# A change to a kernel

A Trainium2 kernel in raw Bass. Each change is traced through the code before it is run; then its result is given, and at the end why.

## The inputs

The reference program's inputs, by name, type and shape:

~~~text
L0_attn_x: float32 [4, 1024, 128]
L0_attn_w_qkv: float32 [128, 384]
L0_attn_b_qkv: float32 [384]
L0_attn_w_out: float32 [128, 128]
L0_attn_b_out: float32 [128]
L0_attn_w1_rpe: float32 [1, 32]
L0_attn_b1_rpe: float32 [32]
L0_attn_w2_rpe: float32 [32, 16]
L0_attn_b2_rpe: float32 [16]
L0_ffn_router_w: float32 [8, 128]
L0_ffn_w_gate: float32 [8, 128, 256]
L0_ffn_w_up: float32 [8, 128, 256]
L0_ffn_w_down: float32 [8, 256, 128]
~~~

## The kernel

This version passes the check below. Parts that the changes do not touch are left out, as marked.

~~~python
import concourse.bass as bass
from concourse import mybir
from contextlib import ExitStack
FP32 = mybir.dt.float32
BF16 = mybir.dt.bfloat16
U32 = mybir.dt.uint32
ALU = mybir.AluOpType
ACT = mybir.ActivationFunctionType
AX = mybir.AxisListType
BATCH, SEQ, DM = 4, 1024, 128
HEADS, DH = 16, 8
RPE = 32
EXPERTS, HID = 8, 256
P = 128
TILES = BATCH * SEQ // P
CH = SEQ // P
GROUPS = TILES // 4
PLANES = 3
# ... lines 19 to 24 stand in the diff
STEPS = UNITS * CH
LEAD = 12
LAG = 3
NORM_AT, SHIFT_AT, COPY_AT = 4, 6, 7
ADDED = (0, 4)
HALVED = (2,)
BODY = 8 * CH
FIRST = 24
TURNS = (STEPS - FIRST - LEAD) // BODY
LOOP_END = FIRST + TURNS * BODY
# ... lines 35 to 48 left out
def wait_apart(engine, semaphore, value, passed):
    engine.wait_ge(semaphore, value)
    engine.sem_inc(passed, 1)
def build(nc, x, w_qkv, b_qkv, w_out, b_out, w1, b1, w2, b2, router_w, w_gate, w_up, w_down, rel_log, out):
    q_planes = nc.dram_tensor("q_planes", [BATCH, HEADS, PLANES * DH, SEQ], BF16).ap()
    k_planes = nc.dram_tensor("k_planes", [BATCH, HEADS, (2 * PLANES - 1) * DH, SEQ], BF16).ap()
    bias_rows = nc.dram_tensor("bias_rows", [2, HEADS, NREL], FP32).ap()
    with ExitStack() as ctx:
        def sb(name, shape, dt=FP32):
            return ctx.enter_context(nc.sbuf_tensor(name, shape, dt))
        xall = sb("xall", [P, TILES, DM])
        vall = sb("vall", [P, TILES, DM])
        oall = sb("oall", [P, TILES, DM])
        wg = sb("wg", [P, EXPERTS, HID])
        wu = sb("wu", [P, EXPERTS, HID])
        wd = sb("wd", [P, EXPERTS, 2, DM])
        wout = sb("wout", [P, DM])
        bout = sb("bout", [P, DM])
        wr = sb("wr", [P, EXPERTS])
        ident = sb("ident", [P, P])
        identb = sb("identb", [P, P], BF16)
# ... lines 70 to 95 stand in the diff
        bq = sb("bq", [P, 1])
        bk = sb("bk", [P, 1])
        bv = sb("bv", [P, DM])
        rel = sb("rel", [RPE, NREL])
        hid = sb("hid", [RPE, NREL])
        w1c = sb("w1c", [RPE, 1])
# ... lines 102 to 125 stand in the diff
        hidden_ready = sem("hidden_ready")
        bias_ps = sem("bias_ps")
        bias_chain = sem("bias_chain")
        bias_ready = sem("bias_ready")
        ebias_ready = sem("ebias_ready")
        bias_stored = sem("bias_stored")
        xn_ready = sem("xn_ready")
# ... lines 133 to 145 stand in the diff
                sp.dma_start(rel[:, :], rel_log.partition_broadcast(RPE)).then_inc(small_loaded, 16)
                for dst, src in ((w1c, w1.rearrange("a j -> j a")), (b1c, b1.rearrange("(j a) -> j a", a=1)),
                                 (w2s, w2), (b2c, b2.rearrange("(h a) -> h a", a=1)),
                                 (wqkv, w_qkv), (bq, b_qkv[0:DM].rearrange("(c a) -> c a", a=1)),
                                 (bk, b_qkv[DM:2 * DM].rearrange("(c a) -> c a", a=1)),
                                 (bv, b_qkv[2 * DM:3 * DM].partition_broadcast(P))):
                    sp.dma_start(dst[:, :], src).then_inc(small_loaded, 16)
                for dst, src in ((wout[:, :], w_out), (bout[:, :], b_out.partition_broadcast(P)),
                                 (wr[:, :], router_w), (wg[:, :, :], w_gate.rearrange("e d h -> d e h")),
                                 (wu[:, :, :], w_up.rearrange("e d h -> d e h")),
# ... lines 156 to 174 stand in the diff
            def _(pool):
                pool.memset(ident[:, :], 0.0).then_inc(const_ready, 1)
                pool.memset(identb[:, :], 0.0).then_inc(const_ready, 1)
                pool.memset(minus_half[:, :], -0.5).then_inc(const_ready, 1)
                pool.iota(iota8[:, :], pattern=[[1, EXPERTS]], base=0, channel_multiplier=0,
                          allow_small_or_imprecise_dtypes=True).then_inc(const_ready, 1)
                pool.memset(mirror[:, :], 0.0).then_inc(const_ready, 1)
                pool.wait_ge(const_ready, 5)
                for m in (ident, identb):
                    pool.affine_select(out=m[:, :], in_=m[:, :], compare_op=ALU.not_equal, fill=1.0, base=0,
# ... lines 185 to 252 stand in the diff
                        last = nc.vector.tensor_scalar(
# ... lines 254 to 293 stand in the diff
                for i in range(4):
# ... lines 295 to 334 stand in the diff
        max_ps = [ps[:, 2 * i:2 * i + 2, :].rearrange("p a b -> p (a b)") for i in range(2)]
        exp_ps = [ps[:, 4 + h, :] for h in range(2)]
# ... lines 337 to 345 stand in the diff
        norm_ps = sem("norm_ps")
        pv_done = sem("pv_done")
        max_done = sem("max_done")
        shifts_high = sem("shifts_high")
        shifts_ready = sem("shifts_ready")
        bias_added = sem("bias_added")
        recip_done = sem("recip_done")
        dve_waits = sem("dve_waits2")
        norm_done = sem("norm_done")
        shift_copied = sem("shift_copied")
# ... lines 356 to 359 left out
        def count_steps(r, i, more=0):
            return i * BODY + (r + more)
        def count_halves(r, i, more):
            return i * (2 * BODY) + (2 * r + more)
        def count_units(r, i, more=0, per=1):
            return i * (BODY // CH * per) + (r // CH + more) * per
        def run_steps(engine, step):
            for g in range(-LEAD, FIRST):
                step(g, 0, g)
            with engine.Fori(0, TURNS) as i:
                for r in range(FIRST, FIRST + BODY):
                    step(r, i, r)
            for g in range(LOOP_END, STEPS + CH):
                step(g, 0, g)
        def added_halves(k):
            return 2 if k in ADDED else 1 if k in HALVED else 0
        added_before = [sum(added_halves(c) for c in range(k)) for k in range(CH + 1)]
        multiplied_before = [sum(1 for c in range(k) if c not in ADDED) for k in range(CH + 1)]
# ... lines 378 to 407 stand in the diff
                    for u in range(8, 16):
                        unit(u, i)
            @block.gpsimd
            def _(pool):
                def step(r, i, g):
                    k, turn = r % CH, r // (BATCH * CH) % 2
                    if not exists("exp", g) or k in ADDED:
                        return
                    if r % (BATCH * CH) == min(set(range(CH)) - set(ADDED)):
                        pool.wait_ge(mul_tab_loaded[turn], i * 16 + (r // (2 * BATCH * CH) + 1) * 16)
                    pool.wait_ge(exp_done, count_halves(r, i, 2))
                    here = slice(512, SEQ) if k in HALVED else slice(0, SEQ)
                    pool.tensor_tensor(prob[k][:, here], prob[k][:, here], mul_tab[turn][:, k * P:k * P + SEQ][:, here],
                                       ALU.mult).then_inc(bias_multiplied, 1)
                run_steps(pool, step)
            @block.scalar
            def _(act):
                def step(r, i, g):
                    k, u = r % CH, r // CH
                    if k == COPY_AT and exists("shift", g - k + SHIFT_AT):
                        act.wait_ge(shift_ps, count_units(r, i, 2))
                        nc.scalar.copy(qst[(u + 1) % 4][ROWS:KROWS, :], shift_rows[(u + 1) % 2])\
                          .then_inc(shift_copied, 1)
                    if exists("exp", g) and k == 0:
                        if u >= 2:
                            act.wait_ge(pv_done, count_units(r, i, -1, CH))
                        b, h8 = u % BATCH, i * (2 * DH) + u // BATCH * DH
                        nc.scalar.copy(vst[u % 2][:, :, 0:DH], vall[:, b * CH:(b + 1) * CH, bass.ds(h8, DH)])\
                          .then_inc(v_staged, 1)
                    if exists("exp", g):
                        if r >= CH:
                            act.wait_ge(pv_done, count_steps(r, i, 1 - CH))
                        for h in range(2):
                            if h < added_halves(k):
                                act.wait_ge(bias_added, count_units(r, i, 0, added_before[CH])
                                            + (added_before[k] + h + 1))
                            else:
                                act.wait_ge(exp_scores, count_halves(r, i, h + 1))
                            nc.scalar.activation(prob[k][:, h * 512:(h + 1) * 512], exp_ps[h], ACT.Exp)\
                              .then_inc(exp_done, 1)
                    if k == LAG and u >= 1 and exists("norm", g - k + NORM_AT):
                        act.wait_ge(pv_done, count_units(r, i, 0, CH))
                        if u >= 3:
                            act.wait_ge(norm_ps, count_units(r, i, -2))
                        nc.scalar.copy(ot_sb[(u - 1) % 2][:, :], ot_ps[(u - 1) % 2]).then_inc(ot_copied, 1)
                run_steps(act, step)
            @block.vector
            def _(dve):
                def step(r, i, g):
                    k, u = r % CH, r // CH
                    if exists("exp", g):
                        turn = r // (BATCH * CH) % 2
                        for h in range(added_halves(k)):
                            at = k * P + h * 512
                            dve.wait_ge(exp_scores, count_halves(r, i, h + 1))
                            nc.vector.tensor_tensor(exp_ps[h], exp_ps[h], bias_tab[turn][:, at:at + 512], ALU.add)\
                              .then_inc(bias_added, 1)
                    if exists("max", g):
                        a = r + LEAD
                        ka, ua, turn = a % CH, a // CH, a // (BATCH * CH) % 2
                        if a % (BATCH * CH) == 0:
                            dve.wait_ge(bias_tab_loaded[turn], i * 16 + (a // (2 * BATCH * CH) + 1) * 16)
                        if ka == 0 and ua >= 2:
                            dve.wait_ge(shifts_ready, count_units(a, i, -1))
                        wait_apart(dve, max_scores, count_steps(a, i, 1), dve_waits)
                        nc.vector.tensor_tensor_reduce(
                            out=max_ps[k % 2], in0=max_ps[k % 2],
                            in1=bias_tab[turn][:, ka * P:ka * P + SEQ], scale=1.0,
                            scalar=-3.0e38, op0=ALU.add, op1=ALU.max,
                            accum_out=row_max[ua % 2][:, ka:ka + 1]).then_inc(max_done, 1)
                    if exists("max", g) and ka == CH - 1:
                        dve.wait_ge(max_done, count_steps(a, i, 1))
                        if ua >= 1:
                            dve.wait_ge(shift_ps, count_units(a, i))
                        nc.vector.tensor_scalar(shifts[:, 0:CH * SHIFT_ROWS:SHIFT_ROWS + 1], row_max[ua % 2][:, :],
                                                -1.0, None, ALU.mult).then_inc(shifts_high, 1)
                        dve.wait_ge(shifts_high, count_units(a, i, 1))
                        nc.vector.scalar_tensor_tensor(shifts[:, CH:CH * SHIFT_ROWS:SHIFT_ROWS + 1],
                                                       row_max[ua % 2][:, :], -1.0,
                                                       shifts[:, 0:CH * SHIFT_ROWS:SHIFT_ROWS + 1],
                                                       ALU.mult, ALU.subtract).then_inc(shifts_ready, 1)
                    if exists("norm", g):
                        dve.wait_ge(norm_ps, count_units(r, i))
                        o = norm_in[(u - 1) % 2].rearrange("p (i j c) -> p i j c", i=2, j=4)
                        nc.vector.reciprocal(rden[u % 2][:, :, :], o[:, :, :, DH]).then_inc(recip_done, 1)
                        dve.wait_ge(recip_done, count_units(r, i))
                        b, h8 = (u - 1) % BATCH, i * (2 * DH) + (u - 1) // BATCH * DH
                        dst = oall[:, b * CH:(b + 1) * CH, bass.ds(h8, DH)].rearrange("p (j i) d -> p i j d", j=4)
                        nc.vector.tensor_tensor(dst, o[:, :, :, 0:DH],
                                                rden[u % 2][:, :, :].unsqueeze(3).to_broadcast([P, 2, 4, DH]), ALU.mult)\
                          .then_inc(norm_done, 1)
                run_steps(dve, step)
                dve.wait_ge(norm_done, UNITS)
            @block.tensor
            def _(pe):
                def step(r, i, g):
                    k, u = r % CH, r // CH
                    if exists("max", g):
                        a = r + LEAD
                        ka, ua = a % CH, a // CH
                        if ka == 0:
                            pe.wait_ge(qk_loaded[ua % 4], i * (2 * 96) + (ua // 4 + 1) * 96)
                        if g + LEAD >= 2:
                            pe.wait_ge(max_done, count_steps(a, i, -1))
                        q, kk, dst = qst[ua % 4], kst[ua % 4], max_ps[k % 2]
                        for c in range(2):
                            last = nc.tensor.matmul(dst[:, c * 512:(c + 1) * 512], q[0:ROWS, ka * P:(ka + 1) * P],
                                                    kk[0:ROWS, c * 512:(c + 1) * 512], start=True, stop=True)
                        last.then_inc(max_scores, 1)
                    if exists("exp", g):
                        if k == 0:
                            pe.wait_ge(shift_copied, count_units(r, i, 1))
                        for h in range(2):
                            if g >= 1:
                                pe.wait_ge(exp_done, count_halves(r, i, h - 1))
                            nc.tensor.matmul(exp_ps[h], kst[u % 4][0:KROWS, k * P:(k + 1) * P],
                                             qst[u % 4][0:KROWS, h * 512:(h + 1) * 512], start=True, stop=True)\
                              .then_inc(exp_scores, 1)
                    if exists("pv", g):
# ... lines 527 to 535 left out
                        for j in range(4):
                            last = nc.tensor.matmul(ot_ps[uc % 2][32 * j:32 * j + 32, :], vst[uc % 2][:, kc, :],
# ... lines 538 to 540 left out
                    if exists("norm", g):
                        pe.wait_ge(ot_copied, count_units(r, i))
                        for c in range(2):
                            last = nc.tensor.transpose(norm_in[(u - 1) % 2][:, c * P:(c + 1) * P],
                                                       ot_sb[(u - 1) % 2][:, c * P:(c + 1) * P], ident[:, :])
                        last.then_inc(norm_ps, 1)
                    if exists("shift", g):
# ... lines 548 to 550 left out
                        for c in range(CH):
                            last = nc.tensor.transpose(shift_rows[(u + 1) % 2][:, c * P:(c + 1) * P],
                                                       shifts[:, c * SHIFT_ROWS:(c + 1) * SHIFT_ROWS], identb[:, :])
                        last.then_inc(shift_ps, 1)
                run_steps(pe, step)
def finish(nc, out, xall, oall, wg, wu, wd, wout, bout, wr, ident, iota8, minus_half, ps):
    out_t = out.rearrange("b (c p) d -> p (b c) d", p=P)
    with ExitStack() as ctx:
        def sb(name, shape, dt=FP32):
            return ctx.enter_context(nc.sbuf_tensor(name, shape, dt))
        def sem(name):
            return ctx.enter_context(nc.semaphore(name))
# ... lines 563 to 565 left out
        stats = sb("stats2", [P, 4, 6])
        mv = sb("mv2", [P, 4, 2])
        rstd = sb("rstd2", [P, 4])
        xn = sb("xn2", [P, 4, DM])
        xt = [sb(f"xt{i}", [P, 512]) for i in range(2)]
# ... lines 571 to 573 left out
        at = sb("at", [P, 4, 2])
# ... lines 575 to 591 left out
        rstd_ready = sem("rstd_ready2")
        xn_ready = sem("xn_ready2")
        xt_ps = sem("xt_ps2")
        xt_ready = sem("xt_ready2")
# ... lines 596 to 601 left out
        pool_waits = sem("pool_waits3")
# ... lines 603 to 625 left out
        def known(j, least):
            return not isinstance(j, int) or j >= least
        with nc.Block() as block:
            @block.sync
            def _(sp):
                def store(j, t):
                    sp.wait_ge(added, j * EXPERTS + EXPERTS)
                    sp.dma_start(out_t[:, bass.ds(j * 4, 4), :], y[t][:, :, :]).then_inc(stored[t], 16)
# ... lines 634 to 636 left out
                for t in range(2):
                    sp.wait_ge(stored[t], GROUPS // 2 * 16)
            @block.gpsimd
            def _(pool):
                with pool.Fori(0, GROUPS) as j:
                    wait_apart(pool, var_ready, j + 1, pool_waits)
                    pool.tensor_scalar(rstd[:, :], mv[:, :, 1], 1e-5, None, ALU.add).then_inc(pow_chain, 1)
                    pool.wait_ge(pow_chain, j + 1)
                    pool.tensor_tensor(rstd[:, :], rstd[:, :], minus_half[:, 0:4], ALU.pow).then_inc(rstd_ready, 1)
            @block.scalar
            def _(act):
                def front(n, j, t):
                    if n == 0:
                        if known(j, 1):
                            act.wait_ge(o_t_ps, j)
                        nc.scalar.copy(o_in[:, :, :], oall[:, bass.ds(j * 4, 4), :]).then_inc(o_staged, 1)
                    if n == 1:
# ... lines 654 to 656 left out
                        nc.scalar.copy(o_t[:, :], side_ps[0]).then_inc(o_t_ready, 1)
                    if n == 2:
                        act.wait_ge(xt_ps, j + 1)
                        nc.scalar.copy(xt[t][:, :], side_ps[0]).then_inc(xt_ready, 1)
# ... lines 661 to 672 left out
            def _(dve):
                def front(n, j, t):
                    base = j * CHAIN
                    if n == 1:
# ... lines 677 to 682 left out
                        nc.vector.tensor_tensor(y[t][:, :, :], side_ps[1].rearrange("p (q c) -> p q c", q=4),
                                                xall[:, bass.ds(j * 4, 4), :], ALU.add).then_inc(chain, 1)
# ... lines 685 to 696 left out
                    if n == 2:
                        dve.wait_ge(var_ready, j + 1)
                        dve.wait_ge(rstd_ready, j + 1)
# ... lines 700 to 703 left out
                    if n == 3:
# ... lines 705 to 716 left out
                        nc.vector.tensor_copy(at[:, :, :], top_at[:, :, 0:2]).then_inc(chain, 1)
                        dve.wait_ge(sig_ready, j + 1)
                        nc.vector.tensor_tensor(total[:, :], sig[:, :, 0], sig[:, :, 1], ALU.add).then_inc(chain, 1)
                        dve.wait_ge(chain, base + 7)
                        nc.vector.tensor_scalar(total[:, :], total[:, :], 1e-10, None, ALU.add).then_inc(chain, 1)
# ... lines 722 to 768 left out
            def _(pe):
                def front(n, j, t):
                    if n == 0:
                        pe.wait_ge(o_staged, j + 1)
                        if known(j, 1):
                            pe.wait_ge(xt_ready, j)
# ... lines 775 to 785 left out
                    if n == 2:
# ... lines 787 to 789 left out
                        last.then_inc(xt_ps, 1)
                    if n == 3:
                        pe.wait_ge(xt_ready, j + 1)
# ... lines 793 to 809 left out
                def expert(e, j, t):
                    if e == 0:
                        pe.wait_ge(xt_ready, j + 1)
# ... lines 813 to 828 left out
def kernel(**inputs):
# ... lines 830 to 834 left out
    rel = _np.minimum(_np.arange(1 - SEQ, SEQ + 1, dtype=_np.float32), SEQ - 1)
# ... lines 836 to 852 left out
~~~

## The check

Each version is built for the chip and then run in the instruction-level simulator with its race detector on. The run must end, and the outputs must be finite and agree with the reference within bounds. A version can fail by a data race, a semaphore race, a deadlock, NaN or inf, wrong values, a read of memory that it has not written, or a refusal by the build. The simulator fills memory that was never written with NaN and refuses most reads of bytes that still belong to an earlier tile.

## Change 1, to the kernel above

~~~diff
--- before.py
+++ after.py
@@ -19,6 +19,7 @@
 ROWS = 96
 SHIFT_ROWS = 2 * CH
 KROWS = ROWS + SHIFT_ROWS
+PLANE_WORDS = PLANES * TILES * P
 TABW = SEQ + SEQ - P
 NREL = 2 * SEQ
 UNITS = HEADS * BATCH
@@ -70,26 +71,41 @@
         mirror = sb("mirror", [P, P])
         iota8 = sb("iota8", [P, EXPERTS])
         minus_half = sb("minus_half", [P, TILES])
-        area = sb("area", [P, 8 * SEQ + 4 * TABW])
+        area = sb("area", [P, PLANE_WORDS + 2 * TABW])
         ps = ctx.enter_context(nc.psum_tensor("ps", [P, 8, 512], FP32))
         qst = [sb(f"qst{i}", [P, SEQ], BF16) for i in range(4)]
         kst = [sb(f"kst{i}", [P, SEQ], BF16) for i in range(4)]
         vst = [sb(f"vst{i}", [P, CH, 32]) for i in range(2)]
         shifts = sb("shifts", [P, CH * SHIFT_ROWS], BF16)
+        tabs = [[area[:, at + i * TABW:at + (i + 1) * TABW] for i in range(2)] for at in (PLANE_WORDS, CH * SEQ)]
+        tabs_loaded = [[ctx.enter_context(nc.semaphore(f"tab{i}_{n}_loaded")) for n in range(2)] for i in range(2)]
+        qk_loaded = [ctx.enter_context(nc.semaphore(f"qk_loaded{i}")) for i in range(4)]
+        def load_tabs(sp, h, turn):
+            for n in range(2):
+                at = bias_rows[n, h, 0:TABW]
+                sp.dma_start(tabs[turn][n], bass.AP(at.tensor, at.offset, [[1, P], [1, TABW]]))\
+                  .then_inc(tabs_loaded[turn][n], 16)
+        def load_operands(sp, head, b, buf):
+            for n in range(PLANES):
+                rows = slice(n * PLANES * DH, (n + 1) * PLANES * DH)
+                sp.dma_start(qst[buf][rows, :], q_planes[b, head, :, :]).then_inc(qk_loaded[buf], 16)
+                sp.dma_start(kst[buf][rows, :], k_planes[b, head, n * DH:(n + PLANES) * DH, :])\
+                  .then_inc(qk_loaded[buf], 16)
         prepare(nc, x, w_qkv, b_qkv, w_out, b_out, w1, b1, w2, b2, router_w, w_gate, w_up, w_down, rel_log,
                 q_planes, k_planes, bias_rows, xall, vall, wg, wu, wd, wout, bout, wr, ident, identb, mirror, iota8,
-                minus_half, area, ps, qst, kst, vst, shifts)
-        attend(nc, q_planes, k_planes, bias_rows, vall, oall, ident, identb, area, ps, qst, kst, vst, shifts)
+                minus_half, area, ps, qst, kst, vst, shifts, load_tabs, load_operands)
+        attend(nc, vall, oall, ident, identb, area, tabs, tabs_loaded, qk_loaded, ps, qst, kst, vst, shifts,
+               load_tabs, load_operands)
         finish(nc, out, xall, oall, wg, wu, wd, wout, bout, wr, ident, iota8, minus_half, ps)
 def prepare(nc, x, w_qkv, b_qkv, w_out, b_out, w1, b1, w2, b2, router_w, w_gate, w_up, w_down, rel_log,
             q_planes, k_planes, bias_rows, xall, vall, wg, wu, wd, wout, bout, wr, ident, identb, mirror, iota8,
-            minus_half, area, ps, qst, kst, vst, shifts):
+            minus_half, area, ps, qst, kst, vst, shifts, load_tabs, load_operands):
     with ExitStack() as ctx:
         def sb(name, shape, dt=FP32):
             return ctx.enter_context(nc.sbuf_tensor(name, shape, dt))
         def sem(name):
             return ctx.enter_context(nc.semaphore(name))
-        half = PLANES * TILES * P // 2
+        half = PLANE_WORDS // 2
         qp = area[:, 0:half].bitcast(BF16).rearrange("p (j t) -> p j t", j=PLANES)
         kp = area[:, half:2 * half].bitcast(BF16).rearrange("p (j t) -> p j t", j=PLANES)
         wqkv = sb("wqkv", [P, 3 * DM])
@@ -102,24 +118,25 @@
         b1c = sb("b1c", [RPE, 1])
         w2s = sb("w2s", [RPE, HEADS])
         b2c = sb("b2c", [HEADS, 1])
-        bias = sb("bias", [HEADS, NREL])
-        ebias = sb("ebias", [HEADS, NREL])
+        bias = rel[0:HEADS, :]
+        ebias = hid[0:HEADS, :]
         bmax = sb("bmax", [HEADS, 1])
         stats = sb("stats", [P, TILES, 6])
         mv = sb("mv", [P, TILES, 2])
         rstd = sb("rstd", [P, TILES])
         xn = sb("xn", [P, 4, DM])
-        xt = sb("xt", [P, 512])
-        xt_rev = sb("xt_rev", [P, 512])
+        xt = [sb(f"xt_q{i}", [P, 512]) for i in range(2)]
+        xt_rev = [sb(f"xt_rev{i}", [P, 512]) for i in range(2)]
         qf = sb("qf", [P, 512])
         kf = sb("kf", [P, 512])
-        kr = sb("kr", [P, 512])
+        kr = [sb(f"kr{i}", [P, 512]) for i in range(2)]
         qr = sb("qr", [P, 512])
-        x_loaded = sem("x_loaded")
+        x_loaded = [sem(f"x_loaded{b}") for b in range(BATCH)]
         small_loaded = sem("small_loaded")
         weights_loaded = sem("weights_loaded")
         const_ready = sem("const_ready")
         v_zeroed = sem("v_zeroed")
+        operands_cleared = sem("operands_cleared")
         stats_ready = sem("stats_ready")
         aggr_ready = sem("aggr_ready")
         rstd_ready = sem("rstd_ready")
@@ -133,13 +150,34 @@
         xt_ps = sem("xt_ps")
         xt_ready = sem("xt_ready")
         qkv_ps = sem("qkv_ps")
-        kf_ready = sem("kf_ready")
+        k_first = sem("k_first")
+        k_rest = sem("k_rest")
+        k_second = sem("k_second")
+        k_split = sem("k_split")
+        q_scaled = sem("q_scaled")
+        q_first = sem("q_first")
+        q_rest = sem("q_rest")
+        q_second = sem("q_second")
+        q_split = sem("q_split")
         v_ready = sem("v_ready")
-        split = sem("split")
-        ksplit = sem("ksplit")
         planes_stored = sem("planes_stored")
         pool_waits = sem("pool_waits1")
-        xt_bank, q_bank, k_bank, v_bank, xt_rev_bank = (ps[:, i, :] for i in range(5))
+        xt_bank, xt_rev_bank = ps[:, 0, :], ps[:, 1, :]
+        q_bank, k_bank, v_bank = ([ps[:, 2 + 3 * t + n, :] for t in range(2)] for n in range(3))
+        def tokens(j):
+            return bass.ds(j * 512, 512)
+        def tokens_rev(j, t):
+            return bass.ds((j + (1 - 2 * t)) * 512, 512)
+        def run_pairs(engine, step):
+            for t in range(2):
+                step(t, t)
+            with engine.Fori(1, BATCH - 1) as b:
+                for t in range(2):
+                    step(b * 2 + t, t)
+            for t in range(2):
+                step(GROUPS - 2 + t, t)
+        def known(j, least):
+            return not isinstance(j, int) or j >= least
         with nc.Block() as block:
             @block.sync
             def _(sp):
@@ -156,19 +194,26 @@
                                  (wd[:, :, :, :], w_down.rearrange("e (c h) d -> h e c d", c=2))):
                     sp.dma_start(dst, src).then_inc(weights_loaded, 16)
                 sp.wait_ge(bias_ready, 1)
-                sp.dma_start(bias_rows[0, :, :], bias[:, :]).then_inc(bias_stored, 16)
+                sp.dma_start(bias_rows[0, :, :], bias).then_inc(bias_stored, 16)
                 sp.wait_ge(ebias_ready, 1)
-                sp.dma_start(bias_rows[1, :, :], ebias[:, :]).then_inc(bias_stored, 16)
-                with sp.Fori(0, BATCH) as b:
-                    sp.wait_ge(split, b * 10 + 10)
+                sp.dma_start(bias_rows[1, :, :], ebias).then_inc(bias_stored, 16)
+                sp.wait_ge(bias_stored, 32)
+                load_tabs(sp, 0, 0)
+                def store_planes(b):
+                    sp.wait_ge(q_split, b * 2 + 2)
                     for j in range(PLANES):
                         sp.dma_start(q_planes[b, :, j * DH:(j + 1) * DH, :], qp[:, j, bass.ds(b * SEQ, SEQ)])\
                           .then_inc(planes_stored, 16)
-                    sp.wait_ge(ksplit, b * 8 + 8)
+                    sp.wait_ge(k_split, b * 2 + 2)
                     for j in range(2 * PLANES - 1):
                         sp.dma_start(k_planes[b, :, j * DH:(j + 1) * DH, :],
                                      kp[:, j % PLANES, bass.ds(b * SEQ, SEQ)]).then_inc(planes_stored, 16)
-                sp.wait_ge(bias_stored, 32)
+                store_planes(0)
+                sp.wait_ge(operands_cleared, 1)
+                for b in range(1, BATCH):
+                    store_planes(b)
+                    sp.wait_ge(planes_stored, b * (3 * PLANES - 1) * 16)
+                    load_operands(sp, 0, b - 1, b - 1)
                 sp.wait_ge(planes_stored, BATCH * (3 * PLANES - 1) * 16)
                 sp.wait_ge(weights_loaded, 6 * 16)
             @block.gpsimd
@@ -185,68 +230,80 @@
                                        pattern=[[-1, P]], channel_multiplier=1).then_inc(const_ready, 1)
                 pool.affine_select(out=mirror[:, :], in_=mirror[:, :], compare_op=ALU.not_equal, fill=1.0,
                                    base=1 - P, pattern=[[1, P]], channel_multiplier=1).then_inc(const_ready, 1)
-                pool.wait_ge(aggr_ready, 1)
-                pool.tensor_scalar(rstd[:, :], mv[:, :, 1], 1e-5, None, ALU.add).then_inc(rstd_ready, 1)
-                pool.wait_ge(rstd_ready, 1)
-                pool.tensor_tensor(rstd[:, :], rstd[:, :], minus_half[:, :], ALU.pow).then_inc(rstd_ready, 1)
-                def split_k(j, side):
-                    here = bass.ds((j + 1 - 2 * side) * 512, 512)
-                    pool.wait_ge(kf_ready, j + 1)
-                    pool.tensor_copy(kp[:, 0, here], kf[:, :]).then_inc(ksplit, 1)
-                    wait_apart(pool, ksplit, j * 4 + 1, pool_waits)
-                    pool.tensor_tensor(kr[:, :], kf[:, :], kp[:, 0, here], ALU.subtract).then_inc(ksplit, 1)
-                    pool.wait_ge(ksplit, j * 4 + 2)
-                    pool.tensor_copy(kp[:, 1, here], kr[:, :]).then_inc(ksplit, 1)
-                    wait_apart(pool, ksplit, j * 4 + 3, pool_waits)
-                    pool.tensor_tensor(kp[:, 2, here], kr[:, :], kp[:, 1, here], ALU.subtract).then_inc(ksplit, 1)
-                with pool.Fori(0, BATCH) as b:
-                    for side in range(2):
-                        split_k(b * 2 + side, side)
+                for b in range(BATCH):
+                    rows = slice(b * CH, (b + 1) * CH)
+                    pool.wait_ge(aggr_ready, b + 1)
+                    pool.tensor_scalar(rstd[:, rows], mv[:, rows, 1], 1e-5, None, ALU.add).then_inc(rstd_ready, 1)
+                    pool.wait_ge(rstd_ready, 2 * b + 1)
+                    pool.tensor_tensor(rstd[:, rows], rstd[:, rows], minus_half[:, rows], ALU.pow)\
+                        .then_inc(rstd_ready, 1)
+                def last_plane(j, t):
+                    wait_apart(pool, k_second, j + 1, pool_waits)
+                    pool.tensor_tensor(kp[:, 2, tokens_rev(j, t)], kr[t][:, :], kp[:, 1, tokens_rev(j, t)],
+                                       ALU.subtract).then_inc(k_split, 1)
+                def step(j, t):
+                    if known(j, 1):
+                        last_plane(j - 1, 1 - t)
+                    if known(j, 2):
+                        pool.wait_ge(k_split, j - 1)
+                    wait_apart(pool, k_first, j + 1, pool_waits)
+                    pool.tensor_tensor(kr[t][:, :], kf[:, :], kp[:, 0, tokens_rev(j, t)], ALU.subtract)\
+                        .then_inc(k_rest, 1)
+                run_pairs(pool, step)
+                last_plane(GROUPS - 1, 1)
             @block.scalar
             def _(act):
                 for b in range(BATCH):
                     act.dma_start(xall[:, b * CH:(b + 1) * CH, :], x[b].rearrange("(c p) d -> p c d", p=P))\
-                       .then_inc(x_loaded, 16)
+                       .then_inc(x_loaded[b], 16)
                 act.wait_ge(small_loaded, 9 * 16)
                 nc.scalar.activation(hid[:, :], rel[:, :], ACT.Relu, bias=b1c[:, :], scale=w1c[:, :])\
                   .then_inc(hidden_ready, 1)
-                act.wait_ge(bias_ready, 1)
-                nc.scalar.activation(ebias[:, :], bias[:, :], ACT.Exp).then_inc(ebias_ready, 1)
-                with act.Fori(0, GROUPS) as j:
+                def second_planes(j, t):
+                    act.wait_ge(q_rest, j + 1)
+                    nc.scalar.copy(qp[:, 1, tokens(j)], qr[:, :]).then_inc(q_second, 1)
+                    act.wait_ge(k_rest, j + 1)
+                    nc.scalar.copy(kp[:, 1, tokens_rev(j, t)], kr[t][:, :]).then_inc(k_second, 1)
+                def step(j, t):
                     act.wait_ge(xt_ps, j + 1)
-                    nc.scalar.copy(xt[:, :], xt_bank)
-                    nc.scalar.copy(xt_rev[:, :], xt_rev_bank).then_inc(xt_ready, 1)
+                    if known(j, 2):
+                        act.wait_ge(qkv_ps, j - 1)
+                    nc.scalar.copy(xt[t][:, :], xt_bank)
+                    nc.scalar.copy(xt_rev[t][:, :], xt_rev_bank).then_inc(xt_ready, 1)
+                    if known(j, 1):
+                        second_planes(j - 1, 1 - t)
+                    act.wait_ge(qkv_ps, j + 1)
+                    nc.scalar.activation(kp[:, 0, tokens_rev(j, t)], k_bank[t], ACT.Identity, bias=bk[:, :])
+                    nc.scalar.activation(kf[:, :], k_bank[t], ACT.Identity, bias=bk[:, :]).then_inc(k_first, 1)
+                    act.wait_ge(q_scaled, j + 1)
+                    nc.scalar.copy(qp[:, 0, tokens(j)], qf[:, :]).then_inc(q_first, 1)
+                    if isinstance(j, int) and j == 1:
+                        act.wait_ge(bias_ready, 1)
+                        nc.scalar.activation(ebias, bias, ACT.Exp).then_inc(ebias_ready, 1)
+                run_pairs(act, step)
+                second_planes(GROUPS - 1, 1)
             @block.vector
             def _(dve):
-                nc.vector.memset(shifts[:, :], 0.0)
                 for i in range(4):
                     nc.vector.memset(qst[i][64:ROWS, :], 0.0)
                     nc.vector.memset(kst[i][64:ROWS, :], 0.0)
-                    nc.vector.memset(kst[i][ROWS:KROWS, :], 1.0)
+                    last = nc.vector.memset(kst[i][ROWS:KROWS, :], 1.0)
+                last.then_inc(operands_cleared, 1)
+                for b in range(BATCH):
+                    dve.wait_ge(x_loaded[b], 16)
+                    for tile in range(b * CH, (b + 1) * CH):
+                        last = nc.vector.bn_stats(stats[:, tile, :], xall[:, tile, :])
+                    last.then_inc(stats_ready, 1)
+                    dve.wait_ge(stats_ready, b + 1)
+                    for tile in range(b * CH, (b + 1) * CH):
+                        last = nc.vector.bn_aggr(mv[:, tile, :], stats[:, tile, :])
+                    last.then_inc(aggr_ready, 1)
+                nc.vector.memset(shifts[:, :], 0.0)
                 nc.vector.memset(vst[0][:, :, :], 0.0)
                 nc.vector.memset(vst[1][:, :, :], 0.0).then_inc(v_zeroed, 1)
                 dve.wait_ge(v_zeroed, 1)
                 for i in range(2):
                     nc.vector.memset(vst[i][:, :, DH:DH + 1], 1.0)
-                dve.wait_ge(bias_ps, 1)
-                nc.vector.tensor_scalar(bias[:, :], ps[0:HEADS, 4:8, :].rearrange("h a b -> h (a b)"), b2c[:, :], None,
-                                        ALU.add).then_inc(bias_chain, 1)
-                dve.wait_ge(bias_chain, 1)
-                nc.vector.reduce_max(bmax[:, :], bias[:, :], AX.X).then_inc(bias_chain, 1)
-                dve.wait_ge(bias_chain, 2)
-                nc.vector.tensor_scalar(bias[:, :], bias[:, :], bmax[:, :], None, ALU.subtract).then_inc(bias_ready, 1)
-                dve.wait_ge(x_loaded, BATCH * 16)
-                with dve.Fori(0, GROUPS) as j:
-                    for q in range(4):
-                        nc.vector.bn_stats(stats[:, bass.ds(j * 4 + q, 1), :].rearrange("p a s -> p (a s)"),
-                                           xall[:, bass.ds(j * 4 + q, 1), :].rearrange("p a s -> p (a s)"))\
-                          .then_inc(stats_ready, 1)
-                dve.wait_ge(stats_ready, TILES)
-                for tile in range(TILES):
-                    last = nc.vector.bn_aggr(mv[:, tile, :], stats[:, tile, :])
-                last.then_inc(aggr_ready, 1)
-                dve.wait_ge(aggr_ready, 1)
-                dve.wait_ge(rstd_ready, 2)
                 def normalise(j):
                     for q in range(4):
                         tile = bass.ds(j * 4 + q, 1)
@@ -254,40 +311,39 @@
                             xn[:, q, :], xall[:, tile, :].rearrange("p a s -> p (a s)"),
                             mv[:, tile, 0], rstd[:, tile], ALU.subtract, ALU.mult)
                     last.then_inc(xn_ready, 1)
-                def split_q(j, side):
-                    here = bass.ds(j * 512, 512)
+                def last_plane(j):
+                    dve.wait_ge(q_second, j + 1)
+                    nc.vector.tensor_tensor(qp[:, 2, tokens(j)], qr[:, :], qp[:, 1, tokens(j)], ALU.subtract)\
+                      .then_inc(q_split, 1)
+                def step(j, t):
+                    if not isinstance(j, int) or j + 1 < GROUPS:
+                        dve.wait_ge(xt_ps, j + 1)
+                        normalise(j + 1)
+                    if known(j, 1):
+                        last_plane(j - 1)
                     dve.wait_ge(qkv_ps, j + 1)
-                    nc.vector.tensor_scalar(qf[:, :], q_bank, bq[:, :], float(DH) ** -0.5, ALU.add, ALU.mult)\
-                      .then_inc(split, 1)
-                    if not isinstance(j, int) or j:
-                        dve.wait_ge(ksplit, j * 4)
-                    nc.vector.tensor_scalar(kf[:, :], k_bank, bk[:, :], None, ALU.add).then_inc(kf_ready, 1)
-                    nc.vector.tensor_tensor(vall[:, bass.ds((j + 1 - 2 * side) * 4, 4), :], v_bank.rearrange("p (q c) -> p q c", q=4),
+                    nc.vector.tensor_scalar(qf[:, :], q_bank[t], bq[:, :], float(DH) ** -0.5, ALU.add, ALU.mult)\
+                      .then_inc(q_scaled, 1)
+                    nc.vector.tensor_tensor(vall[:, bass.ds((j + (1 - 2 * t)) * 4, 4), :],
+                                            v_bank[t].rearrange("p (q c) -> p q c", q=4),
                                             bv[:, :].unsqueeze(1).to_broadcast([P, 4, DM]), ALU.add)\
                       .then_inc(v_ready, 1)
-                    dve.wait_ge(split, j * 5 + 1)
-                    nc.vector.tensor_copy(qp[:, 0, here], qf[:, :]).then_inc(split, 1)
-                    dve.wait_ge(split, j * 5 + 2)
-                    nc.vector.tensor_tensor(qr[:, :], qf[:, :], qp[:, 0, here], ALU.subtract).then_inc(split, 1)
-                    dve.wait_ge(split, j * 5 + 3)
-                    nc.vector.tensor_copy(qp[:, 1, here], qr[:, :]).then_inc(split, 1)
-                    dve.wait_ge(split, j * 5 + 4)
-                    nc.vector.tensor_tensor(qp[:, 2, here], qr[:, :], qp[:, 1, here], ALU.subtract)\
-                      .then_inc(split, 1)
-                def step(j, side):
-                    dve.wait_ge(xt_ps, j + 1)
-                    normalise(j + 1)
-                    split_q(j, side)
+                    dve.wait_ge(q_first, j + 1)
+                    nc.vector.tensor_tensor(qr[:, :], qf[:, :], qp[:, 0, tokens(j)], ALU.subtract)\
+                      .then_inc(q_rest, 1)
+                    if isinstance(j, int) and j == 1:
+                        nc.vector.reduce_max(bmax[:, :], bias, AX.X).then_inc(bias_chain, 1)
+                        dve.wait_ge(bias_chain, 2)
+                        nc.vector.tensor_scalar(bias, bias, bmax[:, :], None, ALU.subtract).then_inc(bias_ready, 1)
+                dve.wait_ge(rstd_ready, 2)
                 normalise(0)
-                for side in range(2):
-                    step(side, side)
-                with dve.Fori(1, BATCH - 1) as b:
-                    for side in range(2):
-                        step(b * 2 + side, side)
-                dve.wait_ge(xt_ps, GROUPS - 1)
-                normalise(GROUPS - 1)
-                split_q(GROUPS - 2, 0)
-                split_q(GROUPS - 1, 1)
+                dve.wait_ge(bias_ps, 1)
+                nc.vector.tensor_scalar(bias, ps[0:HEADS, 4:8, :].rearrange("h a b -> h (a b)"), b2c[:, :], None,
+                                        ALU.add).then_inc(bias_chain, 1)
+                dve.wait_ge(bias_chain, 1)
+                dve.wait_ge(rstd_ready, 2 * BATCH)
+                run_pairs(dve, step)
+                last_plane(GROUPS - 1)
             @block.tensor
             def _(pe):
                 pe.wait_ge(hidden_ready, 1)
@@ -295,40 +351,43 @@
                     last = nc.tensor.matmul(ps[0:HEADS, 4 + i, :], w2s[:, :], hid[:, i * 512:(i + 1) * 512],
                                             start=True, stop=True)
                 last.then_inc(bias_ps, 1)
-                pe.wait_ge(bias_chain, 1)
                 pe.wait_ge(const_ready, 8)
-                pe.wait_ge(small_loaded, 9 * 16)
-                def project(j, first):
+                def transpose(j):
                     pe.wait_ge(xn_ready, j + 1)
-                    if not first:
+                    if known(j, 1):
                         pe.wait_ge(xt_ready, j)
                     for q in range(4):
-                        last = nc.tensor.transpose(xt_bank[:, q * P:(q + 1) * P], xn[:, q, :], ident[:, :])
+                        nc.tensor.transpose(xt_bank[:, q * P:(q + 1) * P], xn[:, q, :], ident[:, :])
                         last = nc.tensor.transpose(xt_rev_bank[:, (3 - q) * P:(4 - q) * P], xn[:, q, :],
                                                    mirror[:, :])
                     last.then_inc(xt_ps, 1)
+                def step(j, t):
+                    if not isinstance(j, int) or j + 1 < GROUPS:
+                        transpose(j + 1)
                     pe.wait_ge(xt_ready, j + 1)
-                    if not first:
-                        pe.wait_ge(v_ready, j)
-                    nc.tensor.matmul(q_bank, wqkv[:, 0:DM], xt[:, :], start=True, stop=True)
-                    nc.tensor.matmul(k_bank, wqkv[:, DM:2 * DM], xt_rev[:, :], start=True, stop=True)
+                    if known(j, 2):
+                        pe.wait_ge(v_ready, j - 1)
+                        pe.wait_ge(k_first, j - 1)
+                    nc.tensor.matmul(q_bank[t], wqkv[:, 0:DM], xt[t][:, :], start=True, stop=True)
+                    nc.tensor.matmul(k_bank[t], wqkv[:, DM:2 * DM], xt_rev[t][:, :], start=True, stop=True)
                     for q in range(4):
-                        last = nc.tensor.matmul(v_bank[:, q * P:(q + 1) * P], xt_rev[:, q * P:(q + 1) * P],
+                        last = nc.tensor.matmul(v_bank[t][:, q * P:(q + 1) * P], xt_rev[t][:, q * P:(q + 1) * P],
                                                 wqkv[:, 2 * DM:3 * DM], start=True, stop=True)
                     last.then_inc(qkv_ps, 1)
-                project(0, True)
-                with pe.Fori(1, GROUPS) as j:
-                    project(j, False)
-def attend(nc, q_planes, k_planes, bias_rows, vall, oall, ident, identb, area, ps, qst, kst, vst, shifts):
+                transpose(0)
+                pe.wait_ge(small_loaded, 9 * 16)
+                pe.wait_ge(bias_chain, 1)
+                run_pairs(pe, step)
+def attend(nc, vall, oall, ident, identb, area, tabs, tabs_loaded, qk_loaded, ps, qst, kst, vst, shifts,
+           load_tabs, load_operands):
     with ExitStack() as ctx:
         def sb(name, shape, dt=FP32):
             return ctx.enter_context(nc.sbuf_tensor(name, shape, dt))
         def sem(name):
             return ctx.enter_context(nc.semaphore(name))
         prob = [area[:, k * SEQ:(k + 1) * SEQ] for k in range(CH)]
-        tab0 = CH * SEQ
-        bias_tab = [area[:, tab0 + i * TABW:tab0 + (i + 1) * TABW] for i in range(2)]
-        mul_tab = [area[:, tab0 + (2 + i) * TABW:tab0 + (3 + i) * TABW] for i in range(2)]
+        bias_tab, mul_tab = ([tabs[turn][n] for turn in range(2)] for n in range(2))
+        bias_tab_loaded, mul_tab_loaded = ([tabs_loaded[turn][n] for turn in range(2)] for n in range(2))
         row_max = [sb(f"row_max{i}", [P, CH]) for i in range(2)]
         ot_sb = [sb(f"ot_sb{i}", [P, 256]) for i in range(2)]
         rden = [sb(f"rden{i}", [P, 2, 4]) for i in range(2)]
@@ -337,9 +396,6 @@
         ot_ps = [ps[:, 6 + i, 0:256] for i in range(2)]
         norm_in = [ps[:, 6 + i, 256:512] for i in range(2)]
         shift_rows = [ps[ROWS:KROWS, 6 + i, :].bitcast(BF16) for i in range(2)]
-        qk_loaded = [sem(f"qk_loaded{i}") for i in range(4)]
-        bias_tab_loaded = [sem(f"bias_tab_loaded{i}") for i in range(2)]
-        mul_tab_loaded = [sem(f"mul_tab_loaded{i}") for i in range(2)]
         max_scores = sem("max_scores")
         exp_scores = sem("exp_scores")
         shift_ps = sem("shift_ps")
@@ -378,30 +434,16 @@
         with nc.Block() as block:
             @block.sync
             def _(sp):
-                def load_tabs(h, turn):
-                    for row, tab, loaded in ((0, bias_tab, bias_tab_loaded), (1, mul_tab, mul_tab_loaded)):
-                        at = bias_rows[row, h, 0:TABW]
-                        sp.dma_start(tab[turn], bass.AP(at.tensor, at.offset, [[1, P], [1, TABW]]))\
-                          .then_inc(loaded[turn], 16)
-                def load_unit(u, i):
-                    head, b, buf = i * 2 + u // BATCH, u % BATCH, u % 4
-                    if u >= 4:
-                        sp.wait_ge(exp_scores, i * (2 * BODY) + (u - 3) * (2 * CH))
-                    for n in range(PLANES):
-                        rows = slice(n * PLANES * DH, (n + 1) * PLANES * DH)
-                        sp.dma_start(qst[buf][rows, :], q_planes[b, head, :, :]).then_inc(qk_loaded[buf], 16)
-                        sp.dma_start(kst[buf][rows, :], k_planes[b, head, n * DH:(n + PLANES) * DH, :])\
-                          .then_inc(qk_loaded[buf], 16)
                 def unit(u, i):
                     h, turn = u // BATCH, u // BATCH % 2
                     if u % BATCH == 0 and u >= 8:
                         sp.wait_ge(pv_done, i * BODY + (h - 1) * BATCH * CH)
-                        load_tabs(i * 2 + h, turn)
-                    load_unit(u, i)
-                load_tabs(0, 0)
-                for u in range(0, 4):
-                    load_unit(u, 0)
-                load_tabs(1, 1)
+                        load_tabs(sp, i * 2 + h, turn)
+                    if u >= 4:
+                        sp.wait_ge(exp_scores, i * (2 * BODY) + (u - 3) * (2 * CH))
+                    load_operands(sp, i * 2 + h, u % BATCH, u % 4)
+                unit(BATCH - 1, 0)
+                load_tabs(sp, 1, 1)
                 for u in range(4, 8):
                     unit(u, 0)
                 with sp.Fori(0, UNITS // 8 - 1) as i:
~~~

### Trace

1. Hunks in order.
 - `PLANE_WORDS = PLANES * TILES * P` = 3·32·128 = 12288.
 - `area` goes from 8192+7680 = 15872 words to 12288+3840 = 16128. `tabs`, `tabs_loaded`, `qk_loaded`, `load_tabs` and `load_operands` move to `build`.
 - `bias` and `ebias` become views of `rel` and `hid`. `xt`, `xt_rev` and `kr` are doubled. `x_loaded` is one semaphore per batch.
 - New semaphores `k_*`, `q_*` and `operands_cleared`. Banks: 0 and 1 for the transposes, 2..4 and 5..7 for q, k, v of each parity.
 - SP stores planes per batch and already loads tables and operands. Pool, ACT, DVE and PE are re-pipelined through `run_pairs`.
 - `attend` takes tables and semaphores as arguments and loads only unit 3 onward first.

2. Area layout. `tabs[0]` covers words 12288..16127 and `tabs[1]` covers 8192..12031. The planes cover 0..12287. Does the early `load_tabs(sp, 0, 0)` hit planes? No: turn 0 starts at `PLANE_WORDS`. `load_tabs(sp, 1, 1)`, which does overlap `kp`, is issued in `attend`, after prepare's `planes_stored` wait for all 4·8·16 = 512. `prob` ends at 8192. Outer growth is 1 KiB; prepare loses 16 KiB of bias tiles and gains 6 KiB, so space needs no sum.

3. Aliases. `bias` overwrites `rel[0:HEADS]`: the Relu reads `rel`, then `hidden_ready`, the matmuls and `bias_ps` precede DVE's write. `ebias` overwrites `hid`: ACT waits `bias_ready`, which follows `bias_ps`, hence the matmul reads of `hid`. The table loads read `bias_rows` after `bias_stored` 32, the total of its two DMAs, so that value has only one meaning.

4. Statistics. Batch b waits `x_loaded[b]` 16, a separate semaphore each. `bn_aggr` follows `stats_ready` b+1. Pool waits `aggr_ready` b+1, then `rstd_ready` 2b+1 between its two operations. `normalise(0)` reads tiles 0..3 after `rstd_ready` 2, which covers rows 0..7. The rest waits for 8. These hold.

5. Start-up cycles? PE does the bias matmuls, then `transpose(0)` on `xn_ready` 1, which DVE gives before waiting for `bias_ps`. DVE then gives `bias_chain` 1, and PE may touch banks 4..7. Step 0: PE's `transpose(1)` needs `xn_ready` 2 and `xt_ready` 1; DVE's `normalise(1)` needs `xt_ps` 1; ACT gives `xt_ready` 1. PE gives `qkv_ps` 1; DVE gives `q_scaled` 1; ACT gives `k_first` and `q_first` 1; DVE gives `q_rest` 1; Pool gives `k_rest` 1. At step 1 ACT's `second_planes(0, 0)` takes those two counts. DVE then sets `bias_ready`, after `q_first` 2, which ACT issues before waiting on it. No cycle.

6. Buffer reuse at middle trip j=4, t=0. Banks 2..4 were last used by j=2: PE waits `v_ready` 3 and `k_first` 3, and the read of `q_bank` precedes the v add on the strict FIFO of DVE. `xt[0]` waits `qkv_ps` 3. `kf` is rewritten by ACT after `k_rest` 4, so Pool's trip-3 read is over. `kr[0]` is rewritten after `k_split` 3, and ACT's read of it is covered by `k_second` 4 in `last_plane(3, 1)`. `qr` is rewritten after `q_second` 4. `tokens_rev(3, 1)` names group 2 and `tokens_rev(4, 0)` group 5, the mirrored pairing.
 Last trip j=7: neither transpose nor normalise is issued beyond group 7, and the trailing `second_planes(7, 1)` and the two `last_plane` calls raise `q_split` and `k_split` to 8.

7. Operand legality. The new ACT writes are bf16 or fp32 into SBUF, reading one PSUM bank with a per-partition bias. Pool reads only SBUF (`kf`, `kr`, `kp`). Each matmul output is one bank of 512 fp32. Nothing to refuse.

8. Plane stores. `store_planes(b)` waits `q_split` and `k_split` 2b+2, so groups 2b and 2b+1 are complete. It issues 3+5 = 8 DMAs, each adding 16 to the single `planes_stored`: 128 per batch. `operands_cleared` orders the memset of rows 64..95 before the loads of rows 0..71.

9. Does the wait that follows prove what the load needs? In `for b in range(1, BATCH)` the order is `store_planes(b)`, then `sp.wait_ge(planes_stored, b * (3 * PLANES - 1) * 16)`, then `load_operands(sp, 0, b - 1, b - 1)`. At b=1 the eight stores of batch 0 and the eight of batch 1 have all been issued before the wait for 128, with up to 256 increments outstanding. Nothing between them waits for batch 0: `q_split` and `k_split` concern producers, not store completion.
 The Trainium skill's page on DMA (Bandwidth & Descriptors) says completion is not FIFO per issuing engine, and that a count can be filled by a later DMA's early engine completions when two in-flight DMAs share a semaphore. So 128 may consist of, say, 112 from batch 0 and 16 from batch 1.
 The load then reads `q_planes[0, 0]` or `k_planes[0, 0, ...]` with a store to it unfinished. Being on the same SP queue gives no order for DRAM written by one DMA and read by another, as the same page states.

10. Other trips. At b=2 the wait is 256 while 384 may be outstanding; at b=3 it is 384 with 512 possible. Each is an intermediate value of a shared semaphore that different increment sets can meet. The final wait for 512 is a full total, but it comes after the three early loads were issued. The long gap between batches makes a stale read unlikely in time, yet a time gap is not an ordering.

11. `attend`. `unit(BATCH - 1, 0)` loads head 0, batch 3, buffer 3 with no table load; buffers 0..2 were given 6·16 = 96 in prepare, matching PE's `(ua // 4 + 1) * 96`. Units 4..7 wait `exp_scores` and load head 1. `tabs_loaded` keeps 16 per load. Consistent.

12. Weighing. Compute pipelining, aliases and banks close. The fault is the wait on `planes_stored` in the batch loop: the increments of batch b can stand in for those of batch b-1. The forecast is a semaphore race on `planes_stored`; the consequent DRAM data race on `q_planes`/`k_planes` has the same root and ranks second, since the ambiguous wait comes before the load.

Verdict before the run: it fails with a semaphore race (chance of passing: 13 in 100).

### Result

The version failed with a semaphore race.

~~~text
SemaphoreRace: SP (I-96) waits for semaphore $140 planes_stored >= 128, which can be met by SP (I-75) (incremented it to 16), SP (I-76) (incremented it to 32), SP (I-77) (incremented it to 48), SP (I-79) (incremented it to 64), SP (I-80) (incremented it to 80), SP (I-81) (incremented it to 96), SP (I-82) (incremented it to 112), SP (I-83) (incremented it to 128) and also by SP (I-86) (incremented it to 144), SP (I-87) (incremented it to 160), SP (I-88) (incremented it to 176), SP (I-90) (incremented it to 192), SP (I-91) (incremented it to 208), SP (I-92) (incremented it to 224), SP (I-93) (incremented it to 240), SP (I-94) (incremented it to 256): on hardware the wait may pass after either. [cut]
~~~

## Trying a fix

Step 9 found it: SP's wait for `planes_stored` >= 128 can be met by I-75 to I-83 and also by I-86 to I-94 (message cut there). Step 10's 256 and 384 share the slip. Each batch needs its own semaphore, waited for at its full 128.

~~~diff
--- before.py
+++ after.py
@@ -161,5 +161,5 @@
         q_split = sem("q_split")
         v_ready = sem("v_ready")
-        planes_stored = sem("planes_stored")
+        planes_stored = [sem(f"planes_stored{b}") for b in range(BATCH)]
         pool_waits = sem("pool_waits1")
         xt_bank, xt_rev_bank = ps[:, 0, :], ps[:, 1, :]
@@ -204,16 +204,16 @@
                     for j in range(PLANES):
                         sp.dma_start(q_planes[b, :, j * DH:(j + 1) * DH, :], qp[:, j, bass.ds(b * SEQ, SEQ)])\
-                          .then_inc(planes_stored, 16)
+                          .then_inc(planes_stored[b], 16)
                     sp.wait_ge(k_split, b * 2 + 2)
                     for j in range(2 * PLANES - 1):
                         sp.dma_start(k_planes[b, :, j * DH:(j + 1) * DH, :],
-                                     kp[:, j % PLANES, bass.ds(b * SEQ, SEQ)]).then_inc(planes_stored, 16)
+                                     kp[:, j % PLANES, bass.ds(b * SEQ, SEQ)]).then_inc(planes_stored[b], 16)
                 store_planes(0)
                 sp.wait_ge(operands_cleared, 1)
                 for b in range(1, BATCH):
                     store_planes(b)
-                    sp.wait_ge(planes_stored, b * (3 * PLANES - 1) * 16)
+                    sp.wait_ge(planes_stored[b - 1], (3 * PLANES - 1) * 16)
                     load_operands(sp, 0, b - 1, b - 1)
-                sp.wait_ge(planes_stored, BATCH * (3 * PLANES - 1) * 16)
+                sp.wait_ge(planes_stored[BATCH - 1], (3 * PLANES - 1) * 16)
                 sp.wait_ge(weights_loaded, 6 * 16)
             @block.gpsimd
~~~

Each `planes_stored[b]` receives exactly eight increments of 16, so 128 can only mean that all of batch b has landed. The loop waits cover batches 0 to 2 and the final wait covers batch 3, so `attend` still starts after every store. Three more semaphores are taken. The remaining risk is a fault that the stop hid, in the later groups or in the early operand loads across the block boundary; the traced counts there agree. Chance of passing: 83 in 100.

The patched version passed the check.

The run confirms that one semaphore per batch cures the reported race; it was not run on a chip. The order of stores and early loads is kept: batch b's stores are still issued before batch b - 1 is awaited. A shared semaphore would also be safe if batch b - 1 were awaited before batch b's stores were issued, so a semaphore per batch is one cure and not a need. The loop's three waits and the final one passed together, none tested alone. The hidden fault that the forecast allowed for did not appear.

## Why change 1 failed

When a wait counts DMA increments, an increment that it did not count is safe only when it is ordered after that wait or after the increments that the wait counted. Batch b's stores are issued before the wait and nothing holds them until batch b - 1 has landed, so they are ordered after neither. The message applies this rule.

Before the change, `planes_stored` was awaited only for `BATCH * (3 * PLANES - 1) * 16` = 512, the full total.

A chip could be harmed: the Trainium skill's DMA page reports stale reads measured on trn2 when two in-flight DMAs shared a semaphore. Here `load_operands` could read unfinished planes (not run).

The trace in hindsight. Step 9 decided it, with its mix of 112 + 16. The message settles the b=1 wait. Step 10's counts for b=2 (256 of 384) and b=3 (384 of 512) recount correctly as increments issued, but no message shown confirms them. Read literally, "384 may be outstanding" overstates: the wait at b=1 has already passed on 128, so at most 256 are still to come.

Step 7 is false twice. "reading one PSUM bank with a per-partition bias" does not fit the copies from `qf`, `qr` and `kr[t]`, which read SBUF with no bias. "Each matmul output is one bank of 512 fp32" fails for the v matmuls, whose outputs are 128 columns each. Legality is unaffected.

The second fault named, the DRAM race, is absent from the patched version: each early load now follows its batch's full 128.

To carry over. When a change adds a wait for an intermediate count, look for increments of that semaphore that the wait does not count and that are ordered neither after the wait nor after the increments it counts. If a later batch's stores are in flight on it too, an intermediate count does not prove that the earlier batch landed.
